# Second relational layer's edge sums: exact three-way bf16 split of the gathered rows, bf16 one-hots, and the semaphores, buffers and turn that go with them

A Trainium2 kernel in raw Bass, reviewed for correctness before it was run.

## The reference

~~~python
import numpy as np
import jax
import jax.numpy as jnp
def _softmax(x, axis=-1):
    return jax.nn.softmax(x, axis=axis)
def _gelu(x):
    return jax.nn.gelu(x, approximate=True)
def _silu(x):
    return jax.nn.silu(x)
def _sigmoid(x):
    return jax.nn.sigmoid(x)
def _layernorm(x, axis=-1, eps=1e-05):
    m = jnp.mean(x, axis=axis, keepdims=True)
    v = jnp.var(x, axis=axis, keepdims=True)
    return (x - m) / jnp.sqrt(v + eps)
def _scatter_add(tgt, idx, src, axis=0):
    return tgt.at[idx].add(src)
def _segment_sum(src, seg, n):
    return jax.ops.segment_sum(src, seg, n)
kernel_name = 'mk_gnn_preln_d2_gnn_r8_53c5c5'
def setup_inputs(seed: int=0):
    np.random.seed(seed)
    _w = jnp.asarray
    def _rec_inputs():
        import jax
        import jax.numpy as jnp
        _gk = jax.random.key(seed)
        x = -0.000202 + 1 * jax.random.normal(jax.random.fold_in(_gk, 1), (12500, 64), jnp.float32)
        _s = jax.random.randint(jax.random.fold_in(_gk, 2), (200000,), 0, 12500, jnp.int32)
        _d = jax.random.randint(jax.random.fold_in(_gk, 3), (200000,), 0, 12500, jnp.int32)
        _loop = jnp.arange(12500, dtype=jnp.int32)
        src = jnp.concatenate([_s, _d, _loop])
        dst = jnp.concatenate([_d, _s, _loop])
        _o = jnp.argsort(dst, stable=True)
        src = src[_o]
        dst = dst[_o]
        edge_type_65 = jax.random.randint(jax.random.fold_in(_gk, 13), (412500,), 0, 65, jnp.int32)
        return (x, src, dst, edge_type_65)
    x, src, dst, edge_type_65 = _rec_inputs()
    def _L0_gnn_setup():
        import jax, jax.numpy as jnp
        import numpy as np
        N_SRC = 12500
        N_DST = 12500
        N_EDGES = 200000
        D = 64
        key = jax.random.key(seed)
        k1, k2, k3 = jax.random.split(key, 3)
        src_emb = jax.random.normal(k1, (N_SRC, D), dtype=jnp.float32)
        edge_src = jax.random.randint(k2, (N_EDGES,), 0, N_SRC, dtype=jnp.int64)
        edge_dst = jax.random.randint(k3, (N_EDGES,), 0, N_DST, dtype=jnp.int64)
        return {'src_emb': src_emb, 'edge_src': edge_src, 'edge_dst': edge_dst, 'n_dst': N_DST}
    _L0_gnn_all = _L0_gnn_setup()
    _L0_gnn_in = {k: v for k, v in _L0_gnn_all.items() if k in ()}
    del _L0_gnn_all
    def _L1_gnn_setup():
        import jax, jax.numpy as jnp
        import numpy as np
        N, E, D, R, L = (6250, 75000, 64, 65, 2)
        def _rgcn_conv(x, src, dst, edge_type, W_r, W_root, b):
            n, d = x.shape
            r = W_r.shape[0]
            seg = dst * r + edge_type
            msg = x[src]
            agg = jax.ops.segment_sum(msg, seg, num_segments=n * r).reshape(n, r, d)
            cnt = jax.ops.segment_sum(jnp.ones((msg.shape[0],), x.dtype), seg, num_segments=n * r).reshape(n, r, 1)
            mean = agg / jnp.maximum(cnt, 1.0)
            out = jnp.einsum('nrd,rdk->nk', mean, W_r)
            return out + x @ W_root + b
        key = jax.random.key(seed)
        ks = jax.random.split(key, 10)
        x = jax.random.normal(ks[0], (N, D), dtype=jnp.float32)
        edge_index = jax.random.randint(ks[1], (2, E), 0, N, dtype=jnp.int64)
        edge_type = jax.random.randint(ks[2], (E,), 0, R, dtype=jnp.int64)
        s = 1.0 / np.sqrt(D)
        W = jax.random.normal(ks[3], (L, R, D, D), dtype=jnp.float32) * s
        root = jax.random.normal(ks[4], (L, D, D), dtype=jnp.float32) * s
        bias = jax.random.normal(ks[5], (L, D), dtype=jnp.float32) * 0.01
        res_W = jax.random.normal(ks[6], (L, D, D), dtype=jnp.float32) * s
        res_b = jax.random.normal(ks[7], (L, D), dtype=jnp.float32) * 0.01
        return {'x': x, 'edge_index': edge_index, 'edge_type': edge_type, 'W': W, 'root': root, 'bias': bias, 'res_W': res_W, 'res_b': res_b}
    _L1_gnn_all = _L1_gnn_setup()
    _L1_gnn_in = {k: v for k, v in _L1_gnn_all.items() if k in ('W', 'root', 'bias', 'res_W', 'res_b')}
    del _L1_gnn_all
    return {'x': x, 'src': src, 'dst': dst, 'edge_type_65': edge_type_65, 'L1_gnn_W': _L1_gnn_in['W'], 'L1_gnn_root': _L1_gnn_in['root'], 'L1_gnn_bias': _L1_gnn_in['bias'], 'L1_gnn_res_W': _L1_gnn_in['res_W'], 'L1_gnn_res_b': _L1_gnn_in['res_b']}
def reference(x, src, dst, edge_type_65, L1_gnn_W, L1_gnn_root, L1_gnn_bias, L1_gnn_res_W, L1_gnn_res_b):
    import jax
    import jax.numpy as jnp
    def _L0_gnn_ref(src_emb, edge_src, edge_dst, n_dst):
        import jax, jax.numpy as jnp
        import numpy as np
        N_SRC = 12500
        N_DST = 12500
        N_EDGES = 200000
        D = 64
        n_src = src_emb.shape[0]
        ones = jnp.ones(edge_src.shape[0], dtype=src_emb.dtype)
        out_deg = jax.ops.segment_sum(ones, edge_src, num_segments=n_src)
        in_deg = jax.ops.segment_sum(ones, edge_dst, num_segments=n_dst)
        src_norm = jnp.clip(out_deg, 1.0) ** (-0.5)
        dst_norm = jnp.clip(in_deg, 1.0) ** (-0.5)
        h_src = src_emb * src_norm[:, None]
        msgs = h_src[edge_src]
        agg = jax.ops.segment_sum(msgs, edge_dst, num_segments=n_dst)
        return agg * dst_norm[:, None]
    def _L1_gnn_ref(x, edge_index, edge_type, W, root, bias, res_W, res_b):
        import jax, jax.numpy as jnp
        import numpy as np
        N, E, D, R, L = (6250, 75000, 64, 65, 2)
        def _rgcn_conv(x, src, dst, edge_type, W_r, W_root, b):
            n, d = x.shape
            r = W_r.shape[0]
            seg = dst * r + edge_type
            msg = x[src]
            agg = jax.ops.segment_sum(msg, seg, num_segments=n * r).reshape(n, r, d)
            cnt = jax.ops.segment_sum(jnp.ones((msg.shape[0],), x.dtype), seg, num_segments=n * r).reshape(n, r, 1)
            mean = agg / jnp.maximum(cnt, 1.0)
            out = jnp.einsum('nrd,rdk->nk', mean, W_r)
            return out + x @ W_root + b
        src, dst = (edge_index[0], edge_index[1])
        h = x
        for l in range(W.shape[0]):
            conv = _rgcn_conv(h, src, dst, edge_type, W[l], root[l], bias[l])
            conv = jax.nn.relu(conv)
            res = jax.nn.relu(h @ res_W[l] + res_b[l])
            h = conv + res
        return h
    edge_index = jnp.stack([src, dst])
    h = jnp.maximum(_layernorm(x, axis=-1), 0.0)
    x = x + _L0_gnn_ref(h, src, dst, 12500)
    h = jnp.maximum(_layernorm(x, axis=-1), 0.0)
    x = x + _L1_gnn_ref(h, edge_index, edge_type_65, L1_gnn_W, L1_gnn_root, L1_gnn_bias, L1_gnn_res_W, L1_gnn_res_b)
    return x
_drawn_inputs = setup_inputs
def setup_inputs(seed=0):
    import zlib
    import numpy as np
    out = dict(_drawn_inputs(seed))
    spreads = {}
    factors = {'L1_gnn_bias': 8.0, 'L1_gnn_res_b': 23.448}
    for name, (base, spread) in spreads.items():
        noise = np.random.default_rng([zlib.crc32(name.encode()), seed]).standard_normal(out[name].shape)
        drawn = base * np.exp(spread * noise) if base else spread * noise
        out[name] = jnp.asarray(drawn.astype(out[name].dtype))
    for name, factor in factors.items():
        out[name] = (out[name] * factor).astype(out[name].dtype)
    return out
~~~

## The kernel before

This version passed the check below.

Parts that the change does not touch are left out, as marked.

~~~python
import concourse.bass as bass
from concourse import mybir
from collections import namedtuple
from contextlib import ExitStack
P = 128
W = P // 2
Turn = namedtuple("Turn", "s m n u v y s_half n_half h_half loads gathers then")
class Chain:
    def __init__(self, eng, sem):
        self.eng, self.sem, self.n, self.base = eng, sem, 0, 0
    def __call__(self, ins, wait_alone=None):
        self.n += 1
        ins.then_inc(self.sem, 1)
        if wait_alone:
            wait_alone(self.eng, self.sem, self.base + self.n)
        else:
            self.eng.wait_ge(self.sem, self.base + self.n)
    def enter(self, i, per):
        self.before, self.per = self.n, per
        self.base, self.n = i * per + self.before, 0
    def leave(self, rounds):
        assert self.n == self.per, (self.n, self.per)
# ... lines 23 to 27 left out
def gnn_kernel(nc, N, E, R, D, x, src, dst, etype, rel_W, root, bias, res_W, res_b,
               tile_base, iota_row, part_col, ident_in, step_diff, out):
    f32, bf16, i32 = mybir.dt.float32, mybir.dt.bfloat16, mybir.dt.int32
    ALU, ACT, AX = mybir.AluOpType, mybir.ActivationFunctionType, mybir.AxisListType
    NB = -(-N // P)
    S = NB
    LEFT = left_of(N)
    OFF = P + LEFT
    TAILS = (S,) if LEFT + N % P == P else (S, S + 1)
    NBK = TAILS[-1] + 1
    T = -(-E // (P * S))
    J = 3
    ROOM = (J, 2 * J, 2 * J)
    K = T // J
    SIGNS = 4
    ET = S * T
    FULL = E // P
    REST = E - FULL * P
    CH = -(-(ET + 2 * T) // P)
    ETP = CH * P
    RUN = P + 1
    RX = R + 2
    YW = RX * D
    BANK = 512
    YC = -(-YW // BANK)
    SG = 3
    YG = -(-YC // SG)
    EPS = 1e-5
    KR = K + 2
    KS = K - 3
    BODY = (1, 0, 1, 1, 1, 1, 0, 1, 1, 1)
    BG, BH = sum(BODY), len(BODY)
    BODIES = (NBK - 5) // (BG + BH)
    LEAVE = NBK - 3 - BODIES * (BG + BH)
    LAST = LEAVE // 2 - (1 - LEAVE // 2 % 2)
    Q = 1 + BODIES * BG + LAST
    NH = NBK - 1 - Q
    ALONE = NH - 1 - BODIES * BH - LAST
    ND = P // 2
    CC = 8
    CHUNKS = ND // CC
    FILLS = 2 * CHUNKS
    FC = CC // 2
    NEAR = 4
    NE = NBK + NBK % 2
    BY_DVE = ((1, 1),)
    DVE_EVICTS = len(BY_DVE) * CHUNKS
    ACT_EVICTS = 2 * FILLS - DVE_EVICTS
    GB = 4
    GROUPS = -(-NH // GB)
    FAR_SRC = 1 << 14
    assert T == J * K and S % 2 == 0 and NBK * P * RX < 1 << 24
    assert FC * NBK <= BANK and N + OFF < FAR_SRC and Q % 2 == 0 and ALONE in range(4)
    HP_WORDS = NBK * 3 * D // 2
    XTRA = max(2 * GB * P, HP_WORDS + Q * T - 3 * ETP)
    HP0 = 3 * ETP + XTRA - HP_WORDS
    CELLS = (FULL + (1 if REST else 0) + 1) * P
    ctx = ExitStack()
    with ctx:
        def sb(name, shape, dt):
            return ctx.enter_context(nc.sbuf_tensor(name, shape, dt))
        def pb(name):
            return ctx.enter_context(nc.psum_tensor(name, [P, BANK], f32))
        def sem(name):
            return ctx.enter_context(nc.semaphore(name))
        h0_table = nc.dram_tensor("h0_table", [NBK * P, D], f32, kind="Internal").ap()
        y_table = [nc.dram_tensor(f"y_table{l}", [NBK * P * RX, D], f32, kind="Internal").ap()
                   for l in range(2)]
        key_row = nc.dram_tensor("key_row", [1 + ETP, P], f32, kind="Internal").ap()
        dump = nc.dram_tensor("dump", [P, 2, 16], f32, kind="Internal").ap()
# ... lines 98 to 139 left out
        stats = sb("stats", [P, 6], f32)
        mv = sb("mv", [P, 2], f32)
        col = sb("col", [P, 4], f32)
        tick = sb("tick", [P, 6], f32)
        nrm = sb("nrm", [P, 4, NE], f32)
        step_key = sb("step_key", [P, 2, T], f32)
        node_f = sb("node_f", [P, NBK], f32)
        node_now = sb("node_now", [P, 1], f32)
        over = sb("over", [P, NH], bf16)
        def flat(t):
            return t[:, :, :].rearrange("p a b -> p (a b)") if len(t.shape) == 3 \
                else t[:, :, :, :].rearrange("p a b c -> p (a b c)")
        w_scr = flat(w_parts).bitcast(f32)
        parts_of = [w_parts[:, :, :],
                    scr[:, 0:3 * YW // 2].bitcast(bf16).rearrange("p (a n) -> p a n", a=3)]
        raw = {"src": w_scr[:, 0:ETP].bitcast(i32), "type": w_sb[:, :].bitcast(i32),
               "dst": scr[:, 0:ETP].bitcast(i32),
               "next": pair_i[:, :], "run": key_col[:, :].bitcast(i32)}
        f_src, f_pair = w_scr[:, 0:ETP], w_sb[:, :]
# ... lines 159 to 170 left out
        QB = -(-NBK // 4)
        block_parts = [(b, min(b + QB, NBK)) for b in range(0, NBK, QB)]
        PARTS = len(block_parts)
# ... lines 174 to 204 left out
        LO_WORDS, HI_WORDS = CC * P // 2, CC * NE // 2
# ... lines 206 to 223 left out
        RC, OC = J * K * (D + 1), J * K * W
        odd_home = (w_raw[:, :], w_scr, w_scr)
        assert RC + OC <= YW
        def rows_of(l, u):
            if u == 0 or ROOM[l] == J:
                return rows
            return odd_home[l][:, 0:RC].rearrange("p (j k d) -> p j k d", j=J, k=K)
        def onehot_of(l, u):
            if u == 0 or ROOM[l] == J:
                return onehot
            return odd_home[l][:, RC:RC + OC].rearrange("p (j k n) -> p j k n", j=J, k=K)
        def idx_of(l, u, j):
            return idx_st[:, u * J + j, :]
        g_at = [0]
        def g_buf(n):
            g_at[0] += n
            return flat(onehot)[:, g_at[0] - n:g_at[0]]
        g_eq, g_dup, g_below, g_target_b = (g_buf(P) for _ in range(4))
        g_rows, g_old, g_new, g_block = (g_buf(D + 1) for _ in range(4))
        g_target, g_rank, g_cnt = (g_buf(1) for _ in range(3))
        g_edge, g_idx = g_buf(3).bitcast(i32), g_buf(3).bitcast(i32)
        TILES = FULL + (1 if REST else 0)
        BEYOND = 1 << 23
        FAR = 1 << 22
        sums_table = [None] + [nc.dram_tensor(f"sums_table{l}", [NBK * P, D + 1], f32, kind="Internal").ap()
                               for l in range(3)]
        cells_of = {name: nc.dram_tensor(f"{name}_cells", [CELLS], i32, kind="Internal").ap()
                    for name in ("src", "dst")}
        slot_table = nc.dram_tensor("slot_table", [GROUPS * GB * P, 2 * D], i32, kind="Internal").ap()
        col_table = nc.dram_tensor("col_table", [2, P, ETP], i32, kind="Internal").ap()
        pair_table = nc.dram_tensor("pair_table", [NB * P * R, 1], f32, kind="Internal").ap()
        sums_ps = [pb(f"sums_ps{i}") for i in range(2)]
        y_ps = [pb(f"y_ps{i}") for i in range(2)]
        t_ps = ctx.enter_context(nc.psum_tensor("t_ps", [P, 2 * BANK], bf16))
# ... lines 258 to 317 left out
        sq_in = sem("sq_in")
        sq_out = sem("sq_out")
        h0_ready = sem("h0_ready")
        h0_saved = sem("h0_saved")
        w_loaded = [sem(f"w_loaded{l}") for l in range(2)]
        b_loaded = [sem(f"b_loaded{l}") for l in range(2)]
        w_ready = [sem(f"w_ready{l}") for l in range(2)]
        passed = sem("passed")
        out_saved = sem("out_saved")
        gathered = [[[sem(f"gathered{l}{u}{j}") for j in range(J)] for u in range(2)] for l in range(3)]
        idx_staged = [sem(f"idx_staged{l}") for l in range(3)]
        onehot_ready = [sem(f"onehot_ready{l}") for l in range(3)]
        agg_done = [sem(f"agg_done{l}") for l in range(3)]
        sums_read = [sem(f"sums_read{l}") for l in range(3)]
        block_done = [sem(f"block_done{l}") for l in range(3)]
        block_read = [sem(f"block_read{l}") for l in range(3)]
        h_ready = [sem(f"h_ready{l}") for l in range(3)]
        hT_done = [sem(f"hT_done{l}") for l in range(2)]
        hT_ready = [sem(f"hT_ready{l}") for l in range(2)]
# ... lines 337 to 344 left out
        N_CONST = 5
        LACK = [max(0, min(K, (S - 1) * T + (j + 1) * K - TILES)) for j in range(J)]
        HEAD = P - OFF % P
        XF = (N - HEAD) // P
        XR = N - HEAD - XF * P
        EVAC = 4
        TG = -(-CH // EVAC)
# ... lines 352 to 356 left out
        Y_AFTER = ((), (0, 1), range(2, YG))
# ... lines 358 to 369 left out
        FIRST = turns_from(0, 0, 0, (1,), BODY[0] if BODIES else 1)[0]
        LEAVING = turns_from(0, 1 + BODIES * BG, 1 + BODIES * BH, (1,) + (0,) * ALONE + (1,) * (LAST - 1), 0)
# ... lines 372 to 377 left out
        def _(sp):
# ... lines 379 to 402 left out
            for to, of in ((iota_f, iota_row), (pcol, part_col), (tbase, tile_base), (ident, ident_in),
                           (diff, step_diff)):
                sp.dma_start(to if to is diff else to[:, :], of).then_inc(loaded["consts"], 16)
            load_column("dst", dst, 0)
            load_column("next", dst, 1)
# ... lines 408 to 605 left out
        def _(pool):
# ... lines 607 to 634 left out
            def gather_heads(g):
                for k in range(members(g)):
                    b = Q + 1 + g * GB + k
                    pool.indirect_dma_start(
                        out=rows_at[:, g % 2, k, :], out_offset=None,
                        in_=cells_of["dst"].rearrange("(r c) -> r c", c=P),
                        in_offset=bass.IndirectOffsetOnAxis(ap=tau[:, b:b + 1], axis=0)).then_inc(row_landed[g % 2], 16)
            def find_starts(g):
                n = members(g)
# ... lines 644 to 684 left out
            pool.wait_ge(hist_done, ET // K + 4)
            pool.memset(flat(rows), 1.0).then_inc(rows_centred, 1)
            pool.wait_ge(rows_centred, 1)
            pool.wait_ge(flag_ready, 1)
            in_windows = pool.value_load(flag[0:1, 0:1], min_val=0, max_val=1)
            with pool.If(in_windows == 1):
                for l in range(3):
                    table = h0_table if l == 0 else y_table[l - 1]
                    if l == 0:
                        pool.wait_ge(h0_saved, H0_SAVED)
                    else:
                        n = YG * NBK
                        for slot in range(2):
                            pool.wait_ge(y_saved[l - 1][slot], 16 * ((n + 1 - slot) // 2 + 1))
                    def gather_group(s, u, j, tiles):
                        q = s * J + j
                        wait_alone(pool, idx_staged[l], q + 1)
                        wait_alone(pool, agg_done[l], q + 1)
                        for k in range(tiles):
                            pool.indirect_dma_start(
                                out=rows_of(l, u)[:, j, k, 0:D], out_offset=None, in_=table,
                                in_offset=bass.IndirectOffsetOnAxis(ap=idx_of(l, u, j)[:, k:k + 1], axis=0))\
                                .then_inc(gathered[l][u][j], 16)
                    with pool.Fori(0, S // 2 - 1 if l else Q // 2) as i:
                        for u in range(2):
                            for j in range(J):
                                gather_group(i * 2 + u, u, j, K)
# ... lines 712 to 716 left out
            with pool.Else():
                for kind in range(4):
                    sums, top = (pair_table, NB * P * R - 1) if kind == 0 else (sums_table[kind], NBK * P - 1)
                    def gather(to, table, idx, top=None):
                        more = {} if top is None else {"bounds_check": top, "oob_is_err": False}
                        pool.indirect_dma_start(out=to, out_offset=None, in_=table,
# ... lines 723 to 752 left out
        def _(act):
            def root_of(n, dst_ap, src_ap, **more):
                act.wait_ge(sq_in, n)
                nc.scalar.activation(dst_ap, src_ap, ACT.Sqrt, **more).then_inc(sq_out, 1)
            def turn(a, to):
                for g in range(TG):
                    n = a * TG + g
# ... lines 760 to 766 left out
            act.wait_ge(heads_summed, 1)
            nc.scalar.activation(head_cnt, sums_ps[0][:, 0:NBK], ACT.Copy).then_inc(heads_copied, 1)
            act.wait_ge(heads_summed, 2)
            nc.scalar.activation(head_sum[0:NBK, :], sums_ps[1][0:NBK, 0:P], ACT.Copy).then_inc(heads_copied, 1)
            act.wait_ge(heads_summed, 3)
            nc.scalar.activation(tau, sums_ps[0][:, 0:NBK], ACT.Copy).then_inc(tau_ready, 1)
            nc.scalar.activation(tau_base, sums_ps[0][:, 0:NBK], ACT.Copy, scale=float(P)).then_inc(tau_ready, 1)
            for n, (b0, b1) in enumerate(block_parts):
                act.wait_ge(xc_ready, n + 1)
# ... lines 776 to 790 left out
            root_of(2, nrm[:, 1, 0:NBK], nrm[:, 1, 0:NBK])
            def stage(l, s, u, j):
                q0 = s * T + j * K
                idx = pair_i if l else src_i
                of = idx[:, q0:q0 + K] if isinstance(s, int) else idx[:, bass.ds(q0, K)]
                nc.scalar.activation(idx_of(l, u, j), of, ACT.Copy).then_inc(idx_staged[l], 1)
            def read_sums(l, s, par):
                act.wait_ge(agg_done[l], s * J + ROOM[l])
                act.wait_ge(block_done[l], s + 1)
                nc.scalar.activation(agg_t[0:D + 1, par, :], sums_ps[par][0:D + 1, 0:2 * P], ACT.Copy)\
                  .then_inc(sums_read[l], 1)
            def copy_hT(l, s, v=0):
                act.wait_ge(hT_done[l], s + 1 + 1)
                nc.scalar.activation(hT[:, v, :, :].rearrange("p a n -> p (a n)"), t_ps[:, 0:2 * P], ACT.Copy)\
                  .then_inc(hT_ready[l], 1)
            def emit_y(l, s, u, i, parts=range(YG), copied=False):
                for g in parts:
                    if g == 0 and not copied:
                        copy_hT(l, s)
                    n = YG * u + g
                    act.wait_ge(y_saved[l][n % 2], (i * YG + n // 2 + 1) * 16)
                    for c in range(g * SG, min(g * SG + SG, YC)):
                        act.wait_ge(y_done[l], s * YC + c + 1)
                        o = (c - g * SG) * BANK
                        nc.scalar.activation(ystage[:, n % 2, o:o + y_cols(c)],
                                             y_ps[c % 2][:, 0:y_cols(c)], ACT.Copy).then_inc(y_read[l], 1)
            act.wait_ge(flag_ready, 1)
            in_windows = act.value_load(flag[0:1, 0:1], min_val=0, max_val=1)
            with act.If(in_windows == 1):
# ... lines 820 to 827 left out
                def spread_root(n):
                    root_of(n, col[:, 2:3], mv[:, 1:2], bias=eps[:, :])
                act.wait_ge(agg_done[0], J)
                for j in range(J):
                    stage(0, 0, 0, j)
                nc.scalar.activation(tick[:, 0:1], eps[:, :], ACT.Copy).then_inc(sums_read[0], 1)
                nc.scalar.activation(col[:, 3:4], eps[:, :], ACT.Copy).then_inc(y_read[0], 1)
                turn(2, key_col)
                turn(3, pair_i)
# ... lines 837 to 887 left out
                for l in (1, 2):
                    ahead = ROOM[l] // J
                    act.wait_ge(agg_done[l], J)
                    for s in range(ahead):
                        for j in range(J):
                            stage(l, s, s, j)
                    nc.scalar.activation(tick[:, l:l + 1], eps[:, :], ACT.Copy).then_inc(sums_read[l], 1)
                    if l < 2:
                        nc.scalar.activation(col[:, 3:4], eps[:, :], ACT.Copy).then_inc(y_read[l], 1)
                    def act_step(i, u, last=False):
                        s = i * 2 + u
                        more = not isinstance(s, int) or s + ahead < S
                        def stage_ahead(j):
                            if more:
                                act.wait_ge(agg_done[l], s * J + j + 1 + ROOM[l])
                                stage(l, s + ahead, (u + ahead) % 2, j)
                        read_sums(l, s, 1 - u)
                        stage_ahead(0)
                        stage_ahead(1)
                        if l < 2:
                            emit_y(l, s, u, i, Y_AFTER[1])
                        stage_ahead(2)
                        if last:
                            read_sums(l, S, 1)
# ... lines 912 to 921 left out
            with act.Else():
                for l in range(2):
                    nc.scalar.activation(col[:, 3:4], eps[:, :], ACT.Copy).then_inc(y_read[l], 1)
                    def finish_act(s, u, i):
                        if l == 0:
# ... lines 927 to 935 left out
        def _(pe):
# ... lines 937 to 984 left out
            pe.wait_ge(signs_read, 1)
            nc.tensor.matmul(deg_ps[:, 0:NBK], diff, signs_sb, start=False, stop=True).then_inc(hist_done, 1)
            pe.wait_ge(over_ready, 1)
            nc.tensor.matmul(block_ps[0:1, 0:NH], ones_col[:, :], over[:, :], start=True, stop=True)\
# ... lines 989 to 1008 left out
            def transform(l, s, parts=range(YG)):
                if 0 in parts:
                    turn_h(l, s)
                    pe.wait_ge(hT_ready[l], s + 1)
                for c in [c for g in parts for c in range(g * SG, min(g * SG + SG, YC))]:
                    transform_chunk(l, s, c)
            def clear_sums(par, width, start=True, stop=False):
                return nc.tensor.matmul(sums_ps[par][0:width, 0:2 * P], zeros_b[:, 0:width], zeros_b[:, 0:2 * P],
                                        start=start, stop=stop)
            def turn_block(l, s, par, first=True):
                width = D + 1 if l == 0 else D
                pe.wait_ge(sums_read[l], s + 2 if first else s + 1)
                pe.wait_ge(block_read[l], s + 1)
                halves = ([(1 - par, 0)] if first else []) + [(par, P)]
                for n, (b, o) in enumerate(halves):
                    ins = nc.tensor.matmul(block_ps[:, 0:width], agg_t[0:width, b, o:o + P], ident[0:width, 0:width],
                                           start=n == 0, stop=n == len(halves) - 1)
                ins.then_inc(block_done[l], 1)
            pe.wait_ge(flag_ready, 1)
            in_windows = pe.value_load(flag[0:1, 0:1], min_val=0, max_val=1)
            with pe.If(in_windows == 1):
                clear_sums(1, D + 1, stop=True).then_inc(agg_done[0], ROOM[0])
                turn(2, "key", f_key)
                turn(3, "pair", f_pair)
                nc.tensor.transpose(t_ps[:, 0:P], ident_b[:, :], ident_b[:, :]).then_inc(block_done[0], 1)
                nc.tensor.transpose(t_ps[:, 0:P], ident_b[:, :], ident_b[:, :]).then_inc(hT_done[0], 1)
                pe.wait_ge(b_loaded[0], 32)
                def add_tiles(s, u, j, half, k0, k1):
                    if k0 == 0:
                        if j == 0:
                            pe.wait_ge(sums_read[0], s + 1)
                            clear_sums(u, D + 1)
                        pe.wait_ge(onehot_ready[0], s * J + j + 1)
                        pe.wait_ge(gathered[0][u][j], half * (16 * K) + 16 * K)
                    for k in range(k0, k1):
                        c = column_of(j * K + k, T, LEFT)
                        ins = nc.tensor.matmul(sums_ps[u][0:D + 1, c:c + W], rows_of(0, u)[:, j, k, 0:D + 1],
                                               onehot_of(0, u)[:, j, k, :], start=False, stop=False)
                    if k1 == K:
                        if j == J - 1:
                            ins = clear_sums(u, D + 1, start=False, stop=True)
                        ins.then_inc(agg_done[0], 1)
                def turn_slots(m):
                    wait_alone(pe, slots_used, m + 1)
# ... lines 1053 to 1098 left out
                THIRDS = [(0, 4), (4, 8), (8, K)] if K > 8 else [(0, 1), (1, 2), (2, K)]
# ... lines 1100 to 1141 left out
                turn_block(0, Q, 0)
                for m in (n - 1, n):
                    pe.wait_ge(hT_ready[0], m)
                    turn_h(0, m)
                    pe.wait_ge(hT_ready[0], m + 1)
                    for c in range(YC):
                        transform_chunk(0, m, c, m % 2)
                for l in (1, 2):
                    width = D
                    clear_sums(1, D + 1, stop=True).then_inc(agg_done[l], ROOM[l])
                    nc.tensor.transpose(t_ps[:, 0:P], ident_b[:, :], ident_b[:, :]).then_inc(block_done[l], 1)
                    if l < 2:
                        nc.tensor.transpose(t_ps[:, 0:P], ident_b[:, :], ident_b[:, :]).then_inc(hT_done[l], 1)
                        pe.wait_ge(w_ready[l], 1)
                        pe.wait_ge(b_loaded[l], 32)
                    def sum_step(i, u, last=False):
                        s = i * 2 + u
                        for j in range(J):
                            q = s * J + j
                            tiles = K - LACK[j] if last else K
                            if j == 0:
                                pe.wait_ge(sums_read[l], s + 1)
                                clear_sums(u, D + 1)
                            ends = last and j == J - 1
                            if l < 2 and j and not ends:
                                transform(l, s, Y_AFTER[j - 1][1:])
                            pe.wait_ge(onehot_ready[l], q + 1)
                            pe.wait_ge(gathered[l][u][j], i * (16 * K) + 16 * tiles)
                            for k in range(tiles):
                                c = column_of(j * K + k, T, LEFT)
                                ins = nc.tensor.matmul(sums_ps[u][0:width, c:c + W], rows_of(l, u)[:, j, k, 0:width],
                                                       onehot_of(l, u)[:, j, k, :], start=False, stop=False)
                            if j == J - 1:
                                ins = clear_sums(u, D + 1, start=False, stop=True)
                            ins.then_inc(agg_done[l], 1)
                            if j == 0:
                                turn_block(l, s, u)
                            if ends:
                                if l < 2:
                                    transform(l, s, Y_AFTER[j - 1][1:])
                                turn_block(l, S, 0)
                            if l < 2:
                                transform(l, s, Y_AFTER[j][0:1])
# ... lines 1185 to 1194 left out
            with pe.Else():
                for kind in range(4):
                    cols = D + 1 if kind else 1
                    def add_tile(t):
# ... lines 1199 to 1203 left out
                        nc.tensor.matmul(sums_ps[1][:, 0:cols], g_eq, g_rows[:, D + 1 - cols:D + 1],
                                         start=True, stop=True).then_inc(g_summed, 1)
                    with pe.Fori(0, FULL) as t:
                        add_tile(t)
# ... lines 1208 to 1210 left out
                    if l in (0, 1):
                        pe.wait_ge(w_ready[l], 1)
                        pe.wait_ge(b_loaded[l], 32)
                        nc.tensor.transpose(t_ps[:, 0:P], ident_b[:, :], ident_b[:, :]).then_inc(hT_done[l], 1)
                        with pe.Fori(0, S // 2) as i:
                            for u in range(2):
                                transform(l, i * 2 + u)
                        for s in TAILS:
                            transform(l, s)
        @block.vector
        def _(dve):
            V = nc.vector
            step = Chain(dve, dve_step)
            dve.wait_ge(loaded["consts"], 16 * N_CONST)
            step(V.tensor_copy(iota[:, :], iota_f[:, :]))
            V.tensor_copy(ident_b[:, :], ident[:, :]).then_inc(ident_ready, 1)
            dve.wait_ge(loaded["src"], 48)
            V.tensor_scalar(f_src, raw["src"], float(OFF), None, ALU.add).then_inc(f_ready["src"], 1)
            dve.wait_ge(loaded["dst"], 48)
            V.tensor_tensor(f_rel.rearrange("p (c e) -> p c e", e=P), raw["dst"].rearrange("p (c e) -> p c e", e=P),
                            tbase[:, :].unsqueeze(2).to_broadcast([P, CH, P]), ALU.subtract)\
             .then_inc(f_ready["rel"], 1)
            dve.wait_ge(tr_read, TG)
            step(V.tensor_single_scalar(src_bits, src_i[:, :], P - 1, ALU.bitwise_and))
            dve.wait_ge(loaded["next"], 48)
# ... lines 1236 to 1243 left out
            step(V.scalar_tensor_tensor(in_win, f_rel, 0.0, ordered, ALU.is_ge, ALU.mult))
            V.scalar_tensor_tensor(in_win, f_rel, W - 1.0, in_win, ALU.is_le, ALU.mult).then_inc(win_ready, 1)
            step(V.tensor_scalar(head_g, raw["next"].rearrange("p (c e) -> p c e", e=P)[:, :, P - 1], float(OFF), None,
                                 ALU.add))
# ... lines 1248 to 1262 left out
            step(V.tensor_scalar_min(src_i[:, :], src_i[:, :], float(NBK * P - 1)))
            V.tensor_copy(col[:, 0:1], eps[:, :]).then_inc(halves_ready, 1)
            dve.wait_ge(loaded["type"], 48)
            V.scalar_tensor_tensor(f_key, raw["dst"], float(R), raw["type"], ALU.mult, ALU.add).then_inc(f_ready["key"], 1)
            step(V.tensor_scalar(f_src, f_src, float(NBK * P - 1), float(RX), ALU.min, ALU.mult))
            dve.wait_ge(f_ready["key"], 1)
# ... lines 1269 to 1280 left out
            dve.wait_ge(sq_read, len(block_parts))
            V.tensor_scalar(nrm[:, 0, 0:NBK], nrm[:, 0, 0:NBK], 1.0 / D, None, ALU.mult).then_inc(sq_in, 1)
            dve.wait_ge(win_summed, 1)
            step(V.tensor_reduce(win_cnt[:, :], block_ps[0:1, 0:P], AX.X, ALU.add))
# ... lines 1285 to 1318 left out
            def make_onehot(l, q, j):
                dve.wait_ge(agg_done[l], q + 1)
                for k in range(K):
                    at = slice(j * K + k, j * K + k + 1)
# ... lines 1323 to 1325 left out
                    else:
                        ins = V.tensor_scalar(to, iota[:, 0:W], step_rel[:, s_par[0], at], step_val[:, s_par[0], at], ALU.is_equal, ALU.mult)
                ins.then_inc(onehot_ready[l], 1)
            def weigh(q, j, s):
                dve.wait_ge(key_loaded[j], s * 16 + 16)
                for k in range(K):
# ... lines 1332 to 1348 left out
            def split_w(l):
# ... lines 1350 to 1354 left out
                step(V.tensor_tensor(to[0:D, 2, :], w_raw[0:D, :], to[0:D, 1, :], ALU.subtract))
                V.tensor_copy(to[D:P, 2, :], to[D:P, 0, :]).then_inc(w_ready[l], 1)
                dve.wait_ge(w_ready[l], 1)
            def finish_block0(s):
# ... lines 1359 to 1361 left out
                dve.wait_ge(block_loaded[0], (s + 1) * 16)
                V.tensor_scalar_max(col[:, 0:1], ps[:, D:D + 1], 1.0).then_inc(sq_in, 1)
                dve.wait_ge(sq_out, s * 2 + 3)
                step(V.reciprocal(col[:, 1:2], col[:, 1:2]))
# ... lines 1366 to 1373 left out
                split_h(0, s)
            def finish_block(l, s, stored=False):
                at = s if isinstance(s, int) else None
                par = s % 2 if at is not None else s_par[0]
# ... lines 1378 to 1380 left out
                else:
                    ps = block_ps
                    dve.wait_ge(block_done[l], s + 2)
                dve.wait_ge(rr_loaded[l][par], ((s - par) // 2 if at is not None else s_half[0]) * 16 + 16)
                step(V.tensor_scalar_max(rr[:, par, D:2 * D], rr[:, par, D:2 * D], 0.0))
                V.tensor_tensor(agg[:, :], ps[:, 0:D], rr[:, par, 0:D], ALU.add).then_inc(block_read[l], 1)
                dve.wait_ge(block_read[l], s + 2)
                step(V.scalar_tensor_tensor(h[:, :], agg[:, :], 0.0, rr[:, par, D:2 * D], ALU.max, ALU.add))
                if l == 1:
                    split_h(1, s)
                else:
                    xs = x_sb[:, at, :] if at is not None else \
                        x_sb[:, bass.ds(s, 1), :].rearrange("p a d -> p (a d)")
                    V.tensor_tensor(xs, xs, h[:, :], ALU.add).then_inc(h_ready[l], 1)
            def split_rows():
                dve.wait_ge(h0_saved, H0_SAVED)
                for a in range(2):
                    for n, (b0, b1) in enumerate(block_parts):
                        dve.wait_ge(part_ready, PARTS + a * PARTS + n + 1)
                        V.tensor_tensor(xc[:, b0:b1, :], xc[:, b0:b1, :], h_cols[:, b0:b1, a * D:(a + 1) * D],
                                        ALU.subtract).then_inc(rest_ready, 1)
            def x_of(at):
                return x_sb[:, at, :] if isinstance(at, int) else x_sb[:, bass.ds(at, 1), :].rearrange("p a d -> p (a d)")
            def ask_deg_root(deg_ap):
                V.tensor_scalar_max(col[:, 0:1], deg_ap, 1.0).then_inc(sq_in, 1)
            def add_to_x(at, root):
                xs = x_of(at)
                dve.wait_ge(sq_out, root)
                step(V.reciprocal(col[:, 1:2], col[:, 1:2]))
                step(V.scalar_tensor_tensor(xs, agg[:, :], col[:, 1:2], xs, ALU.mult, ALU.add), wait_alone)
                step(V.bn_stats(stats[:, :], xs), wait_alone)
                V.bn_aggr(mv[:, :], stats[:, :]).then_inc(sq_in, 1)
# ... lines 1413 to 1417 left out
            def take_gathered(s):
                dve.wait_ge(block_done[0], s + 2)
                V.tensor_copy(agg[:, :], block_ps[:, 0:D])
                V.tensor_copy(edge_cnt[:, 2:3], block_ps[:, D:D + 1]).then_inc(block_read[0], 1)
                dve.wait_ge(block_read[0], s + 2)
            def take_counted(m):
# ... lines 1424 to 1435 left out
            def split_slots(m, v):
                dve.wait_ge(slots_turned, m + 1)
                V.tensor_copy(slot_i, block_ps[:, 0:D]).then_inc(slots_read, 1)
                dve.wait_ge(slots_read, m + 1)
                step(V.tensor_single_scalar(slot_lo, slot_i, P - 1, ALU.bitwise_and))
# ... lines 1441 to 1461 left out
            with dve.If(in_windows == 1):
                for v in range(2):
                    dve.wait_ge(slots_saved[v], (GROUPS + 1 - v) // 2 * 16)
                V.tensor_copy(col[:, 0:1], eps[:, :]).then_inc(h_ready[0], 1)
                V.tensor_copy(tick[:, 3:4], eps[:, :]).then_inc(block_read[0], 1)
                V.tensor_copy(stats[:, 0:1], eps[:, :]).then_inc(applied_read, 1)
                dve.wait_ge(tr_done, 4 * TG)
                def ahead(m, s, v, u, loads, gathers):
# ... lines 1470 to 1534 left out
                take_gathered(Q)
                ask_deg_root(edge_cnt[:, 2:3])
                add_to_x(Q, spread_root_at(Q + NH) + 1)
                norm_x(Q + NH, Q, spread_root_at(Q + NH) + 2)
                split_w(1)
                dve.wait_ge(cols_back, 32)
                for l in (1, 2):
                    V.tensor_copy(col[:, 0:1], eps[:, :]).then_inc(h_ready[l], 1)
                    V.tensor_copy(tick[:, 3 + l:4 + l], eps[:, :]).then_inc(block_read[l], 1)
                    with dve.Fori(0, S // 2) as i:
                        s_half[0] = i
                        step.enter(i, {1: 2 * (7 + 2 * J), 2: 2 * 4}[l])
                        for u in range(2):
                            s = i * 2 + u
                            s_par[0] = u
                            take_step(l, s, u)
                            for j in range(J):
                                q = s * J + j
                                if l == 1:
                                    weigh(q, j, s)
                                make_onehot(l, q, j)
                                if j == 1:
                                    finish_block(l, s)
                        step.leave(S // 2)
                    s_half[0] = None
                    for s in TAILS:
                        finish_block(l, s)
                    if l == 1:
                        for j in range(J):
                            dve.wait_ge(key_loaded[j], S * 16 + 16)
            with dve.Else():
                step.n, step.base = n_before, 0
                dve.wait_ge(h0_saved, H0_SAVED)
                V.memset(scr[:, :], 0.0).then_inc(zeros_ready, 1)
                dve.wait_ge(zeros_ready, 1)
                g_chain = Chain(dve, g_step)
# ... lines 1571 to 1574 left out
                for kind in range(4):
# ... lines 1576 to 1578 left out
                    def add_tile(t):
# ... lines 1580 to 1587 left out
                        if kind >= 2:
# ... lines 1589 to 1591 left out
                            g_chain(V.tensor_tensor(g_idx[:, 1:2], g_rank, e_type, ALU.add))
                        V.tensor_copy(g_target_b, g_target.to_broadcast([P, P])).then_inc(g_idx_ready, 1)
                        dve.wait_ge(g_turned, kind * TILES + t + 1)
                        g_chain(V.tensor_scalar(g_eq, sums_ps[0][:, 0:P], g_target, None, ALU.is_equal))
# ... lines 1596 to 1600 left out
                        if kind >= 2:
                            g_chain(V.tensor_scalar_max(g_rank, g_cnt, 1.0))
                            g_chain(V.reciprocal(g_rank, g_rank))
                            g_chain(V.tensor_scalar(g_rows[:, 0:D], g_rows[:, 0:D], g_rank, None, ALU.mult))
                        V.tensor_copy(g_rank, eps[:, :]).then_inc(g_rows_ready, 1)
                        dve.wait_ge(g_summed, kind * TILES + t + 1)
                        cols = D + 1 if kind else 1
# ... lines 1608 to 1633 left out
_NAMES = ["x", "src", "dst", "edge_type_65", "L1_gnn_W", "L1_gnn_root", "L1_gnn_bias", "L1_gnn_res_W",
          "L1_gnn_res_b"]
def layout(N, E):
# ... lines 1637 to 1643 left out
    return {
        "tile_base": np.ascontiguousarray(base.reshape(ch, P).T.astype(np.float32)),
        "iota_row": np.tile(np.arange(2 * P, dtype=np.float32), (P, 1)),
# ... lines 1647 to 1650 left out
def kernel(**inputs):
# ... lines 1652 to 1657 left out
    N, D = inputs["x"].shape
    E = inputs["src"].shape[0]
    for name, a in [(n, inputs[n]) for n in _NAMES] + list(layout(N, E).items()):
        a = _np.ascontiguousarray(a)
        arrays[f"in_{name}"] = a
        args.append(nc.dram_tensor(f"in_{name}", a.shape, _mybir.dt.from_np(a.dtype), kind="ExternalInput").ap())
    args.append(nc.dram_tensor("out_0", (N, D), _mybir.dt.float32, kind="ExternalOutput").ap())
# ... lines 1665 to 1668 left out
~~~

## The change

For the last aggregation (l = 2) the change replaces fp32 one-hot matmuls by bf16 ones without losing precision. VectorE scales each gathered row by its edge weight and cuts it into three truncated bf16 parts held in the upper halves of fp32 words. TensorE adds the parts into 128 PSUM partitions, and a stacked identity `two_ident` folds the two halves together when the block is turned. A new semaphore `rows_split` releases row and index buffers as soon as the split has read them, so gathers can run ahead of the matmuls.

~~~diff
--- before.py
+++ after.py
@@ -145,8 +145,9 @@
         step_key = sb("step_key", [P, 2, T], f32)
         node_f = sb("node_f", [P, NBK], f32)
         node_now = sb("node_now", [P, 1], f32)
         over = sb("over", [P, NH], bf16)
+        two_ident = sb("two_ident", [P, D], f32)
         def flat(t):
             return t[:, :, :].rearrange("p a b -> p (a b)") if len(t.shape) == 3 \
                 else t[:, :, :, :].rearrange("p a b c -> p (a b c)")
         w_scr = flat(w_parts).bitcast(f32)
@@ -231,8 +232,13 @@
         def onehot_of(l, u):
             if u == 0 or ROOM[l] == J:
                 return onehot
             return odd_home[l][:, RC:RC + OC].rearrange("p (j k n) -> p j k n", j=J, k=K)
+        parts_b = [scr[:, v * K * 4 * D:(v + 1) * K * 4 * D].rearrange("p (k a d) -> p k a d", k=K, a=4)
+                   for v in range(2)]
+        def upper_half(ap):
+            return ap.bitcast(bf16).rearrange("p k (d b) -> p k d b", b=2)[:, :, :, 1]
+        onehot_b = flat(onehot).bitcast(bf16).rearrange("p (u j k n) -> p u j k n", u=2, j=J, k=K)
         def idx_of(l, u, j):
             return idx_st[:, u * J + j, :]
         g_at = [0]
         def g_buf(n):
@@ -323,8 +329,9 @@
         b_loaded = [sem(f"b_loaded{l}") for l in range(2)]
         w_ready = [sem(f"w_ready{l}") for l in range(2)]
         passed = sem("passed")
         out_saved = sem("out_saved")
+        rows_split = sem("rows_split")
         gathered = [[[sem(f"gathered{l}{u}{j}") for j in range(J)] for u in range(2)] for l in range(3)]
         idx_staged = [sem(f"idx_staged{l}") for l in range(3)]
         onehot_ready = [sem(f"onehot_ready{l}") for l in range(3)]
         agg_done = [sem(f"agg_done{l}") for l in range(3)]
@@ -698,9 +705,9 @@
                             pool.wait_ge(y_saved[l - 1][slot], 16 * ((n + 1 - slot) // 2 + 1))
                     def gather_group(s, u, j, tiles):
                         q = s * J + j
                         wait_alone(pool, idx_staged[l], q + 1)
-                        wait_alone(pool, agg_done[l], q + 1)
+                        wait_alone(pool, rows_split if l == 2 else agg_done[l], q + 1)
                         for k in range(tiles):
                             pool.indirect_dma_start(
                                 out=rows_of(l, u)[:, j, k, 0:D], out_offset=None, in_=table,
                                 in_offset=bass.IndirectOffsetOnAxis(ap=idx_of(l, u, j)[:, k:k + 1], axis=0))\
@@ -796,9 +803,10 @@
                 nc.scalar.activation(idx_of(l, u, j), of, ACT.Copy).then_inc(idx_staged[l], 1)
             def read_sums(l, s, par):
                 act.wait_ge(agg_done[l], s * J + ROOM[l])
                 act.wait_ge(block_done[l], s + 1)
-                nc.scalar.activation(agg_t[0:D + 1, par, :], sums_ps[par][0:D + 1, 0:2 * P], ACT.Copy)\
+                held = P if l == 2 else D + 1
+                nc.scalar.activation(agg_t[0:held, par, :], sums_ps[par][0:held, 0:2 * P], ACT.Copy)\
                   .then_inc(sums_read[l], 1)
             def copy_hT(l, s, v=0):
                 act.wait_ge(hT_done[l], s + 1 + 1)
                 nc.scalar.activation(hT[:, v, :, :].rearrange("p a n -> p (a n)"), t_ps[:, 0:2 * P], ACT.Copy)\
@@ -898,9 +906,9 @@
                         s = i * 2 + u
                         more = not isinstance(s, int) or s + ahead < S
                         def stage_ahead(j):
                             if more:
-                                act.wait_ge(agg_done[l], s * J + j + 1 + ROOM[l])
+                                act.wait_ge(rows_split if l == 2 else agg_done[l], s * J + j + 1 + ROOM[l])
                                 stage(l, s + ahead, (u + ahead) % 2, j)
                         read_sums(l, s, 1 - u)
                         stage_ahead(0)
                         stage_ahead(1)
@@ -1016,13 +1024,15 @@
                 return nc.tensor.matmul(sums_ps[par][0:width, 0:2 * P], zeros_b[:, 0:width], zeros_b[:, 0:2 * P],
                                         start=start, stop=stop)
             def turn_block(l, s, par, first=True):
                 width = D + 1 if l == 0 else D
+                held = P if l == 2 else width
+                whole = two_ident[:, :] if l == 2 else ident[0:width, 0:width]
                 pe.wait_ge(sums_read[l], s + 2 if first else s + 1)
                 pe.wait_ge(block_read[l], s + 1)
                 halves = ([(1 - par, 0)] if first else []) + [(par, P)]
                 for n, (b, o) in enumerate(halves):
-                    ins = nc.tensor.matmul(block_ps[:, 0:width], agg_t[0:width, b, o:o + P], ident[0:width, 0:width],
+                    ins = nc.tensor.matmul(block_ps[:, 0:width], agg_t[0:held, b, o:o + P], whole,
                                            start=n == 0, stop=n == len(halves) - 1)
                 ins.then_inc(block_done[l], 1)
             pe.wait_ge(flag_ready, 1)
             in_windows = pe.value_load(flag[0:1, 0:1], min_val=0, max_val=1)
@@ -1147,9 +1157,10 @@
                     for c in range(YC):
                         transform_chunk(0, m, c, m % 2)
                 for l in (1, 2):
                     width = D
-                    clear_sums(1, D + 1, stop=True).then_inc(agg_done[l], ROOM[l])
+                    held = P if l == 2 else D + 1
+                    clear_sums(1, held, stop=True).then_inc(agg_done[l], ROOM[l])
                     nc.tensor.transpose(t_ps[:, 0:P], ident_b[:, :], ident_b[:, :]).then_inc(block_done[l], 1)
                     if l < 2:
                         nc.tensor.transpose(t_ps[:, 0:P], ident_b[:, :], ident_b[:, :]).then_inc(hT_done[l], 1)
                         pe.wait_ge(w_ready[l], 1)
@@ -1160,20 +1171,30 @@
                             q = s * J + j
                             tiles = K - LACK[j] if last else K
                             if j == 0:
                                 pe.wait_ge(sums_read[l], s + 1)
-                                clear_sums(u, D + 1)
+                                clear_sums(u, held)
                             ends = last and j == J - 1
                             if l < 2 and j and not ends:
                                 transform(l, s, Y_AFTER[j - 1][1:])
                             pe.wait_ge(onehot_ready[l], q + 1)
-                            pe.wait_ge(gathered[l][u][j], i * (16 * K) + 16 * tiles)
+                            if l == 2:
+                                pe.wait_ge(rows_split, q + 1 + ROOM[l])
+                            else:
+                                pe.wait_ge(gathered[l][u][j], i * (16 * K) + 16 * tiles)
                             for k in range(tiles):
                                 c = column_of(j * K + k, T, LEFT)
+                                if l == 2:
+                                    tile = parts_b[(u + j) % 2][:, k, :, :].rearrange("p a d -> p (a d)")\
+                                        .bitcast(bf16).rearrange("p (d b) -> p d b", b=2)[:, :, 1]
+                                    for a in (0, P):
+                                        ins = nc.tensor.matmul(sums_ps[u][:, c:c + W], tile[:, a:a + P],
+                                                               onehot_b[:, u, j, k, :], start=False, stop=False)
+                                    continue
                                 ins = nc.tensor.matmul(sums_ps[u][0:width, c:c + W], rows_of(l, u)[:, j, k, 0:width],
                                                        onehot_of(l, u)[:, j, k, :], start=False, stop=False)
                             if j == J - 1:
-                                ins = clear_sums(u, D + 1, start=False, stop=True)
+                                ins = clear_sums(u, held, start=False, stop=True)
                             ins.then_inc(agg_done[l], 1)
                             if j == 0:
                                 turn_block(l, s, u)
                             if ends:
@@ -1222,8 +1243,9 @@
             V = nc.vector
             step = Chain(dve, dve_step)
             dve.wait_ge(loaded["consts"], 16 * N_CONST)
             step(V.tensor_copy(iota[:, :], iota_f[:, :]))
+            step(V.tensor_tensor(two_ident[:, :], ident[:, 0:D], ident[:, D:P], ALU.add))
             V.tensor_copy(ident_b[:, :], ident[:, :]).then_inc(ident_ready, 1)
             dve.wait_ge(loaded["src"], 48)
             V.tensor_scalar(f_src, raw["src"], float(OFF), None, ALU.add).then_inc(f_ready["src"], 1)
             dve.wait_ge(loaded["dst"], 48)
@@ -1391,8 +1413,32 @@
                 else:
                     xs = x_sb[:, at, :] if at is not None else \
                         x_sb[:, bass.ds(s, 1), :].rearrange("p a d -> p (a d)")
                     V.tensor_tensor(xs, xs, h[:, :], ALU.add).then_inc(h_ready[l], 1)
+            def split_step(i, u, last=False):
+                s = i * 2 + u
+                s_par[0] = u
+                take_step(2, s, u)
+                for j in range(J):
+                    q = s * J + j
+                    dve.wait_ge(agg_done[2], q + 1)
+                    for k in range(K):
+                        at = j * K + k
+                        ins = V.tensor_scalar(onehot_b[:, u, j, k, :], iota[:, 0:W], step_rel[:, u, at:at + 1], None,
+                                              ALU.is_equal)
+                    ins.then_inc(onehot_ready[2], 1)
+                    tiles = K - LACK[j] if last else K
+                    dve.wait_ge(gathered[2][u][j], i * (16 * K) + 16 * tiles)
+                    to = parts_b[(u + j) % 2]
+                    dve.wait_ge(agg_done[2], q - 1 + ROOM[2])
+                    step(V.tensor_tensor(
+                        to[:, :, 0, :], rows_of(2, u)[:, j, :, 0:D],
+                        step_val[:, u, j * K:(j + 1) * K].unsqueeze(2).to_broadcast([P, K, D]), ALU.mult))
+                    step(V.tensor_tensor(to[:, :, 1, :], to[:, :, 0, :], upper_half(to[:, :, 0, :]), ALU.subtract))
+                    V.tensor_tensor(to[:, :, 2, :], to[:, :, 1, :], upper_half(to[:, :, 1, :]), ALU.subtract)\
+                     .then_inc(rows_split, 1)
+                    if j == 1:
+                        finish_block(2, s)
             def split_rows():
                 dve.wait_ge(h0_saved, H0_SAVED)
                 for a in range(2):
                     for n, (b0, b1) in enumerate(block_parts):
@@ -1540,19 +1586,35 @@
                 dve.wait_ge(cols_back, 32)
                 for l in (1, 2):
                     V.tensor_copy(col[:, 0:1], eps[:, :]).then_inc(h_ready[l], 1)
                     V.tensor_copy(tick[:, 3 + l:4 + l], eps[:, :]).then_inc(block_read[l], 1)
+                    if l == 2:
+                        V.tensor_copy(col[:, 1:2], eps[:, :]).then_inc(rows_split, ROOM[l])
+                        dve.wait_ge(gathered[2][0][0], 16 * K)
+                        for to in parts_b:
+                            step(V.memset(to[:, :, 3, :], 0.0))
+                        with dve.Fori(0, S // 2 - 1) as i:
+                            s_half[0] = i
+                            step.enter(i, 2 * (4 + 2 * J))
+                            for u in range(2):
+                                split_step(i, u)
+                            step.leave(S // 2 - 1)
+                        s_half[0] = None
+                        for u in range(2):
+                            split_step(S // 2 - 1, u, u == 1)
+                        for s in TAILS:
+                            finish_block(l, s)
+                        continue
                     with dve.Fori(0, S // 2) as i:
                         s_half[0] = i
-                        step.enter(i, {1: 2 * (7 + 2 * J), 2: 2 * 4}[l])
+                        step.enter(i, 2 * (7 + 2 * J))
                         for u in range(2):
                             s = i * 2 + u
                             s_par[0] = u
                             take_step(l, s, u)
                             for j in range(J):
                                 q = s * J + j
-                                if l == 1:
-                                    weigh(q, j, s)
+                                weigh(q, j, s)
                                 make_onehot(l, q, j)
                                 if j == 1:
                                     finish_block(l, s)
                         step.leave(S // 2)
~~~

## The check

The check is the build for the chip, then a run in the instruction-level simulator with its race detector on. The run must end, and the outputs must be finite and agree with the reference within bounds. The ways it can end:

A. it passes
B. a data race: two accesses to the same memory (SBUF, PSUM or DRAM) that nothing orders, a PSUM bank conflict among them
C. a semaphore race: a wait that different increments can meet, or an increment or clear that is not ordered with a wait and can change what the wait sees
D. deadlock or hang: instructions wait on each other for ever, whether the build finds the cycle, the simulator stops, or the run times out
E. NaN or inf turns up in an output or on the way
F. wrong values: finite, but they differ from the reference by more than the check allows
G. a read of memory that was never written or still holds another tile's data, or an access out of bounds
H. the build refuses the kernel: no space, an operand or instruction that the hardware rules do not allow, or a check of the builder such as low-precision accumulation
I. the chip stops the program with an error

## The review, before the run

Numbers used: S = 98, T = 33, J = 3, K = 11, ROOM[2] = 6, TILES = 3223, LACK = (0, 0, 11).

**Row buffers.** Pool writes `rows_of(2, u)`, and only DVE reads it in this phase.
- Group q waits `rows_split >= q + 1`. The count starts at 6 and gains one per group, so group q-6, the last user of the buffer, has been split.
- The first six gathers no longer wait on `agg_done` directly. They still wait on `idx_staged[2]`, which ACT raises only after `agg_done[2] >= J`. PE raises that after its layer 1 matmuls, so the old readers are ordered.

**Index buffers.** `stage_ahead` waits `rows_split >= s*J + j + 1 + ROOM`. DVE waited on `gathered` before that increment, so the DMA has finished with the index tile.

**`parts_b`.**
- The parity of q = 3s + j equals that of u + j, so consecutive groups alternate buffers on both engines.
- DVE waits `agg_done[2] >= q - 1 + 6`, so groups up to q-2 are done, as two buffers need.
- PE waits `rows_split >= q + 1 + 6`, the increment of this group's third subtraction. The earlier operations are `step`-chained.
- The two buffers take 5632 words of `scr`, inside the 6432 that held layer 1's weight parts. The first write follows `dve.wait_ge(gathered[2][0][0], 16 * K)`. Pool issues that gather only after all `y_saved[1]`, so PE has finished reading the weights.
- Slot 3 is zeroed and waited on before the loop.

**One-hots.** `onehot_b` holds 2·3·11·64 = 4224 bf16, exactly the fp32 buffer. `agg_done[2] >= q + 1` frees group q-6.

**Deadlock.**
- `finish_block(2, s)` needs `turn_block(s)`. That needs group (s, 0) and ACT's `read_sums(s)`, which precedes ACT's waits on `rows_split`.
- DVE's j = 2 split needs only group 3s to be done. No cycle found.
- The early wait on `gathered[2][0][0]` follows the credit of 6, so Pool can move.

**Counts.**
- The old four steps per block plus two per group give 2·(4 + 2J) = 20 per trip, as `step.enter` states. A mismatch would trip the assert.
- Trips 0..47 are looped and 48 is peeled. In the last step j = 2 has no tiles. DVE waits 48·176, already reached, and splits older finite rows that PE never reads. PE's `ins` then comes from `clear_sums`.

**PSUM.** Both clears use `held` = 128 for l = 2, so every partition read by `read_sums` has been written. Bank use and the `sums_read` wait are unchanged.

**Numerics.** Truncation leaves 16 significant bits, then 8, so the third part fits bf16 exactly. Index 1 is the upper half of a little-endian word. Products with a one-hot of 1 are exact and the sums are fp32. Partition d holds parts 0 and 2, partition d + 64 holds part 1, and `two_ident` adds them.

**Build.** The strided bf16 operands keep partitions in dim 0 and are element-aligned. Mixed fp32/bf16 subtraction already occurs in `split_w`. The three-dimensional `bitcast` in `upper_half`, the declared partition counts of `agg_t` and `zeros_b`, and room for 256 more bytes per partition rest on parts left out.

**Least trusted place.** The first `turn_block(2, 0, 0)` reads `agg_t[0:128, 1, 0:P]` and `agg_t[0:128, 0, P:2P]`.
- The first was just written over 128 partitions. The second is not written in this phase until `read_sums(2, 1, 0)`.
- Earlier phases wrote only partitions 0..64 through `read_sums`. If nothing else filled 65..127, this matmul reads NaN into block 0.
- Block 0 is padding (OFF = P + LEFT), so finite leftovers do no harm, but NaN would be visible on the way.
- Layer 0 seems to have the same need: its first turn would read that half before any `read_sums` fills it. The passing version must then have filled it somewhere in the omitted set-up. A fill over all 128 partitions is the natural form, but no shown line proves it.

Everything that can be traced in the shown code closes, so passing is the likelier result.

Chances: A 0.68, B 0.04, C 0.01, D 0.03, E 0.09, F 0.03, G 0.05, H 0.06, I 0.01.

Forecast: A

## The result

The version passed the check. It also gave the right result on a Trainium2 chip.

## Which parts matter

Each of these was run through the same check:

- the change without its part at lines 1169 to 1226 (from `pe.wait_ge(gathered[l][u][j], i * (16 * K) + 16 * tiles)`) of the kernel before: read memory that it had not written, or went out of bounds ("RuntimeError: Attempt to read data for sbuf tensor two_ident (id: 51) accessed memory that's uninitialized")
- the change without its part at lines 1395 to 1554 (from `def split_rows():`) of the kernel before: deadlocked ("DeadlockException: Deadlock detected! / simulate(): machine quiescent with 40 timeline(s) still parked — deadlock: /   core 0 I-14632: parked on DeviceAcquire { device: Engine { engine: PE, component: WAIT_STAGE }, role: OTHER, parts: DeviceParts { mask: 65535, mode: 0 } }")

## Why

**Row buffers and `rows_split`.** In code order, DVE first gives the credit `V.tensor_copy(col[:, 1:2], eps[:, :]).then_inc(rows_split, ROOM[l])`, which is 6. It then waits `dve.wait_ge(gathered[2][0][0], 16 * K)`.
- Pool's group q waits `rows_split >= q + 1`, so group q - 6, the last user of that buffer, has been split.
- PE's group q waits `pe.wait_ge(rows_split, q + 1 + ROOM[l])`, which only that group's own second subtraction, its third operation, can reach.

The run without the part from `def split_rows():` on removes both the credit and the per-group increments. Pool's first gather then waits for `rows_split >= 1`, PE's first group for 7, and ACT's `stage_ahead(0)` for 7. The old DVE loop can still make one-hots, but its `finish_block(2, 0)` comes after group 1 and waits for `block_done[2] >= 2`. That increment comes from PE's `turn_block`, which stands after PE's `rows_split` wait. So Pool, PE and ACT wait on increments that DVE no longer makes, and DVE waits on PE. The tool reported a deadlock with an instruction parked on acquiring PE's wait stage; it does not say which line I-14632 is.

**`two_ident`.** DVE writes it with `step(V.tensor_tensor(two_ident[:, :], ident[:, 0:D], ident[:, D:P], ALU.add))`. The `step` makes DVE wait for its completion, so every later DVE increment that PE waits on, such as `onehot_ready[2]`, also orders this write before `turn_block`. The run without lines 1169 to 1226 loses the write and stops on an uninitialized read of `two_ident`. That run also dropped the bf16 matmuls, so it tests the fold's operand and not those matmuls.

**`agg_t` over 128 partitions.** The first `turn_block(2, 0, 0)` reads a half that `read_sums` has not yet written in this phase. The reduced run shows that the simulator refuses such a read of SBUF when it was never written. The whole version passed, so partitions 65..127 had been written by then. The line that does it is among those left out.

**`parts_b`.** Since 3s + j and u + j have the same parity, consecutive groups alternate between the two buffers. DVE's `dve.wait_ge(agg_done[2], q - 1 + ROOM[2])` means that groups up to q - 2 are done. A threshold one lower would let DVE overwrite parts that PE may still read (not run). The 5632 words lie inside `scr`, where layer 1's 6432 words of weight parts stood. The wait on the first gather puts the first write after layer 1's transforms, because Pool waits for all `y_saved[1]` first.

**PSUM.** The matmuls now write 128 partitions, and both clears use `held = P if l == 2 else D + 1`. By the Trainium skill's PSUM page, a clearing matmul resets the written-bits only in the 32-partition quadrants that it writes. A 65-wide clear would leave partitions 65..127 adding onto older data: the bits of 96..127 are not cleared, and by the same page the clear's own write sets the bits of 65..95 without touching their data (not run).

**Numbers.** Truncation takes 8 significant bits, the exact remainder has 16, and the next has 8, so three bf16 parts hold the fp32 product. The slice `tile[:, a:a + P]` puts parts 0 and 2 on partitions d and part 1 on d + 64, and `two_ident` has ones at both. Reading half 0 in place of half 1 would add the wrong bits (not run).

**Last step.** `LACK` is (0, 0, 11). The final group has no tiles, DVE's threshold 48·176 is already reached, and PE's increment comes from `clear_sums`.

**Not settled.** No run isolates the `parts_b` threshold, the width of the clears, the parity or the choice of half. No run shown measures a gain in speed.

## On a chip

Here the question is answered for this version, since the result states that it also gave the right result on a Trainium2 chip. By the Trainium skill's PSUM page the written-bits and data that earlier kernels left in PSUM persist on a core; the 128-wide clears cover this for layer 2's sums. No timing is shown.

## The review in hindsight

The forecast was right. The deciding step was counting `rows_split` as 6 plus one per group and setting that against the thresholds on Pool, ACT and PE. The deadlock in the run without the DVE part is what one expects if these waits depend on those increments, though the message names no semaphore.

The least trusted place, `agg_t` partitions 65..127, was a fair doubt, and only the pass closed it. The comparison with layer 0 was weak support: there `turn_block` reads `agg_t[0:width, ...]` with width 65, so it shows a need for partitions 0..64 only.

There is a slip in counting: each group has two subtractions, not three, and the increment is on the second. There are also two real flaws. The review says that if nothing filled those partitions "this matmul reads NaN into block 0", which suits letter E. The reduced run shows that the simulator stops at such an SBUF read, which would be G, so the weight between the two was the wrong way round.

It also states that `two_ident` adds the two halves but never says who writes it or what orders that write before PE. The `step(...)` around the write, followed by the later `onehot_ready[2]` wait on PE, answers this, and one of the reduced runs failed exactly where that write was missing.

## What to carry to other kernels

When a change moves a buffer's reader to another engine, find every wait that used the old release and check that the new semaphore has both an opening credit and one increment per group; without the producer, all the waiters stop. When an accumulation grows to more partitions, check the clear, the evacuation copy, the staging tile and the operand that folds them, each over the new width. For every new constant tile, name its writer and the wait that carries it to its first reader: the simulator refuses most reads of SBUF that was never written, as it did here for `two_ident`.
